# Taking the attention layer-norm statistics during the first expert pass and keeping them per token group until the attention streams use them

A Trainium2 kernel in raw Bass, reviewed for correctness before it was run.

## The reference

~~~python
import numpy as np
import jax
import jax.numpy as jnp
def _softmax(x, axis=-1):
    return jax.nn.softmax(x, axis=axis)
def _gelu(x):
    return jax.nn.gelu(x, approximate=True)
def _silu(x):
    return jax.nn.silu(x)
def _sigmoid(x):
    return jax.nn.sigmoid(x)
def _layernorm(x, axis=-1, eps=1e-05):
    m = jnp.mean(x, axis=axis, keepdims=True)
    v = jnp.var(x, axis=axis, keepdims=True)
    return (x - m) / jnp.sqrt(v + eps)
def _scatter_add(tgt, idx, src, axis=0):
    return tgt.at[idx].add(src)
def _segment_sum(src, seg, n):
    return jax.ops.segment_sum(src, seg, n)
kernel_name = 'mk_macaron_d1_jaxref_r8_043eac'
def setup_inputs(seed: int=0):
    np.random.seed(seed)
    _w = jnp.asarray
    def _L0_attn_setup():
        import jax, jax.numpy as jnp
        import numpy as np
        from jax import lax
        N_EMBD = 128
        N_HEAD = 16
        HEAD_DIM = N_EMBD // N_HEAD
        EPS = 1e-06
        B, T = (4, 256)
        def _feature_map(x):
            return jax.nn.elu(x) + 1.0
        key = jax.random.key(seed)
        ks = jax.random.split(key, 5)
        scale = 1.0 / np.sqrt(N_EMBD)
        return {'x': jax.random.normal(ks[0], (B, T, N_EMBD), jnp.float32), 'W_attn': jax.random.normal(ks[1], (N_EMBD, 3 * N_EMBD), jnp.float32) * scale, 'b_attn': jax.random.normal(ks[2], (3 * N_EMBD,), jnp.float32) * 0.01, 'W_proj': jax.random.normal(ks[3], (N_EMBD, N_EMBD), jnp.float32) * scale, 'b_proj': jax.random.normal(ks[4], (N_EMBD,), jnp.float32) * 0.01}
    _L0_attn_in = _L0_attn_setup()
    def _L0_ffn_setup():
        import jax, jax.numpy as jnp
        import numpy as np
        B, S = (4, 64)
        H = 128
        I = 352
        E = 8
        K = 2
        IS = 176
        key = jax.random.key(seed)
        ks = jax.random.split(key, 8)
        def init(k, shape, fan_in):
            return (jax.random.normal(k, shape, jnp.float32) / np.sqrt(fan_in)).astype(jnp.float32)
        return {'hidden_states': jax.random.normal(ks[0], (B, S, H), jnp.float32), 'gate_w': init(ks[1], (H, E), H), 'Wg': init(ks[2], (E, H, I), H), 'Wu': init(ks[3], (E, H, I), H), 'Wd': init(ks[4], (E, I, H), I), 'Sg': init(ks[5], (H, IS), H), 'Su': init(ks[6], (H, IS), H), 'Sd': init(ks[7], (IS, H), IS)}
    _L0_ffn_in = _L0_ffn_setup()
    _d = {'L0_attn_x': _L0_attn_in['x'], 'L0_attn_W_attn': _L0_attn_in['W_attn'], 'L0_attn_b_attn': _L0_attn_in['b_attn'], 'L0_attn_W_proj': _L0_attn_in['W_proj'], 'L0_attn_b_proj': _L0_attn_in['b_proj'], 'L0_ffn_gate_w': _L0_ffn_in['gate_w'], 'L0_ffn_Wg': _L0_ffn_in['Wg'], 'L0_ffn_Wu': _L0_ffn_in['Wu'], 'L0_ffn_Wd': _L0_ffn_in['Wd'], 'L0_ffn_Sg': _L0_ffn_in['Sg'], 'L0_ffn_Su': _L0_ffn_in['Su'], 'L0_ffn_Sd': _L0_ffn_in['Sd']}
    _x0 = _d['L0_attn_x']
    _d['L0_attn_x'] = jax.random.normal(jax.random.fold_in(jax.random.key(seed), 1), (32, 256, 128), dtype=_x0.dtype)
    del _x0
    return _d
def reference(L0_attn_x, L0_attn_W_attn, L0_attn_b_attn, L0_attn_W_proj, L0_attn_b_proj, L0_ffn_gate_w, L0_ffn_Wg, L0_ffn_Wu, L0_ffn_Wd, L0_ffn_Sg, L0_ffn_Su, L0_ffn_Sd):
    def _L0_attn_ref(x, W_attn, b_attn, W_proj, b_proj):
        import jax, jax.numpy as jnp
        import numpy as np
        from jax import lax
        N_EMBD = 128
        N_HEAD = 16
        HEAD_DIM = N_EMBD // N_HEAD
        EPS = 1e-06
        B, T = (4, 256)
        def _feature_map(x):
            return jax.nn.elu(x) + 1.0
        Bb, Tt, C = x.shape
        qkv = x @ W_attn + b_attn
        q, k, v = jnp.split(qkv, 3, axis=-1)
        def to_heads(t):
            return t.reshape(Bb, Tt, N_HEAD, HEAD_DIM).transpose(1, 0, 2, 3)
        q = _feature_map(to_heads(q))
        k = _feature_map(to_heads(k))
        v = to_heads(v)
        def step(carry, inp):
            kv, ksum = carry
            qt, kt, vt = inp
            kv = kv + kt[..., :, None] * vt[..., None, :]
            ksum = ksum + kt
            num = jnp.einsum('bhi,bhij->bhj', qt, kv)
            den = jnp.einsum('bhi,bhi->bh', qt, ksum)[..., None] + EPS
            return ((kv, ksum), num / den)
        init = (jnp.zeros((Bb, N_HEAD, HEAD_DIM, HEAD_DIM), x.dtype), jnp.zeros((Bb, N_HEAD, HEAD_DIM), x.dtype))
        _, y = lax.scan(step, init, (q, k, v))
        y = y.transpose(1, 0, 2, 3).reshape(Bb, Tt, C)
        return y @ W_proj + b_proj
    def _L0_ffn_ref(hidden_states, gate_w, Wg, Wu, Wd, Sg, Su, Sd):
        import jax, jax.numpy as jnp
        import numpy as np
        B, S = (4, 64)
        H = 128
        I = 352
        E = 8
        K = 2
        IS = 176
        b, s, h = hidden_states.shape
        x = hidden_states.reshape(-1, h)
        T = x.shape[0]
        logits = x @ gate_w
        top_v, top_i = jax.lax.top_k(logits, K)
        top_p = jax.nn.softmax(top_v, axis=-1)
        combine = jnp.zeros((T, E), x.dtype).at[jnp.arange(T)[:, None], top_i].add(top_p)
        g = jnp.einsum('th,ehi->tei', x, Wg)
        u = jnp.einsum('th,ehi->tei', x, Wu)
        d = jnp.einsum('tei,eih->teh', jax.nn.silu(g) * u, Wd)
        expert_out = jnp.einsum('te,teh->th', combine, d)
        shared = jax.nn.silu(x @ Sg) * (x @ Su) @ Sd
        return (expert_out + shared).reshape(b, s, h)
    x = L0_attn_x
    x = x + 0.5 * _L0_ffn_ref(_layernorm(x, axis=-1), L0_ffn_gate_w, L0_ffn_Wg, L0_ffn_Wu, L0_ffn_Wd, L0_ffn_Sg, L0_ffn_Su, L0_ffn_Sd)
    x = x + _L0_attn_ref(_layernorm(x, axis=-1), L0_attn_W_attn, L0_attn_b_attn, L0_attn_W_proj, L0_attn_b_proj)
    x = x + 0.5 * _L0_ffn_ref(_layernorm(x, axis=-1), L0_ffn_gate_w, L0_ffn_Wg, L0_ffn_Wu, L0_ffn_Wd, L0_ffn_Sg, L0_ffn_Su, L0_ffn_Sd)
    return x
_drawn_inputs = setup_inputs
def setup_inputs(seed=0):
    import zlib
    import numpy as np
    out = dict(_drawn_inputs(seed))
    spreads = {}
    factors = {'L0_attn_b_attn': 3.526, 'L0_attn_b_proj': 3.795}
    for name, (base, spread) in spreads.items():
        noise = np.random.default_rng([zlib.crc32(name.encode()), seed]).standard_normal(out[name].shape)
        drawn = base * np.exp(spread * noise) if base else spread * noise
        out[name] = jnp.asarray(drawn.astype(out[name].dtype))
    for name, factor in factors.items():
        out[name] = (out[name] * factor).astype(out[name].dtype)
    return out
~~~

## The kernel before

This version passed the check below.

Parts that the change does not touch are left out, as marked.

~~~python
import math
from contextlib import ExitStack
import concourse.bass as bass
from concourse import mybir
F32, F16, I32, U32 = mybir.dt.float32, mybir.dt.float16, mybir.dt.int32, mybir.dt.uint32
ALU = mybir.AluOpType
ACT = mybir.ActivationFunctionType
AX = mybir.AxisListType
P = 128
D = 128
E = 8
K = 2
FI = 352
FS = 176
B, S = 32, 256
T = B * S
TILE = P
NJ = 4
GT = NJ * TILE
NG = T // GT
HEADS, HD = 16, 8
BLK = 256
HALVES = BLK // P
NBLK = T * K // BLK + E
NC = 3
FP = NC * P
SC = 2
UNITS = SC
SW = FS // SC
REGION = T + BLK
ROWS = E * REGION + E * BLK
WORDS = 130
NOTOK = float(1 << 20)
SX, SWT, SH, SY, SBIAS = 10, 8, 2, 4, 10
SF = SX + SWT
ONE_ROW = 32
KAPPA = 1.0 / 0.3755206739412637 ** 2
R1, R2 = -3.3344031124410334, 4.997372853377801
EPS_LN, EPS_DEN = 1e-5, 1e-6
VD = HD + 1
KVW = HEADS * HD * VD
PHASES = 5
LAST = 4
MERGED = 12
COMPLETE = 10
XE = 4
ROWS_AHEAD = 4
def macaron(nc, x, w_attn, b_attn, w_proj, b_proj, gate_w, wg, wu, wd, sg, su, sd, out):
    ctx = ExitStack()
    with ctx:
        def sb(name, shape, dt=F32):
            return ctx.enter_context(nc.sbuf_tensor(name, shape, dt))
        def ps(name, shape, dt=F32):
            return ctx.enter_context(nc.psum_tensor(name, shape, dt))
        def sem(name):
            return ctx.enter_context(nc.semaphore(name))
        routed = nc.dram_tensor("routed_rows", (ROWS, WORDS), F32).ap()
        result = nc.dram_tensor("expert_results", (K * T, D), F32).ap()
        X = sb("X", [P, T // P * D])
        PR = sb("PR", [P, NG * NJ * K])
        WGU = sb("WGU", [P, 2, 2 * E * FP], F16)
        WG, WU = WGU[:, :, 0:E * FP], WGU[:, :, E * FP:2 * E * FP]
        WD = sb("WD", [P, 2, E * NC * D], F16)
        GW = sb("GW", [P, 2, E], F16)
        SGW = sb("SGW", [P, 2, FS], F16)
        SUW = sb("SUW", [P, 2, FS], F16)
        SDW = sb("SDW", [P, 2, SC * D], F16)
        AW = sb("AW", [P, 2, 3 * D], F16)
        PW = sb("PW", [P, 2, D], F16)
        WSIZE = E * NC * D
# ... lines 71 to 73 left out
        def reused(pattern, **sizes):
            n, at = 1, taken[0]
            for size in sizes.values():
                n *= size
            taken[0] += n
            return space[:, at:at + n].rearrange(pattern, **sizes)
        prod = sb("prod", [P, 2, KVW])
        small_w = prod[:, :, :].rearrange("p a w -> p (a w)")
        bias_f = sb("bias_f", [P, 4 * D])
        bias_l = sb("bias_l", [P, 4 * D], F16)
        bias = sb("bias", [P, 4 * D], F16)
        rows_a = sb("rows_a", [P, P], F16)
        rows_p = sb("rows_p", [P, P], F16)
        ident = sb("ident", [P, P], F16)
        ident32 = sb("ident32", [P, P])
        ident_y = sb("ident_y", [P, P])
        exp_shift = sb("exp_shift", [P, 1])
        before = sb("before", [P, P], F16)
        ones16 = sb("ones16", [P, P], F16)
        upto = sb("upto", [P, P])
        ones32 = sb("ones32", [P, P])
        expert_no = sb("expert_no", [P, NJ, E])
        block_no = sb("block_no", [P, NBLK])
        counts = sb("counts", [P, (NG + 1) * E])
        base_i = sb("base_i", [P, E], I32)
        region0 = sb("region0", [P, E])
        pad_rows = sb("pad_rows", [P, HALVES, WORDS])
        xn = sb("xn", [P, 2, NJ, D])
        stats = sb("stats", [P, 4, NJ, 6])
        mv = sb("mv", [P, 4, NJ, 2])
        var = sb("var", [P, 4, NJ])
        rstd = sb("rstd", [P, 4, NJ])
        shift = sb("shift", [P, 4, NJ])
        newton = sb("newton", [P, 4, NJ])
        row = [sb(f"row{v}", [P, NJ, WORDS]) for v in range(ROWS_AHEAD)]
        xT = [sb(f"xT{u}", [P, 2, GT], F16) for u in range(2)]
        lg = sb("lg", [P, NJ, E])
        top = sb("top", [P, NJ, E])
        which = sb("which", [P, NJ, E], U32)
        margin = sb("margin", [P, NJ])
        pick = sb("pick", [P, K, NJ, E])
        chosen = sb("chosen", [P, NJ, E], F16)
        posb = sb("posb", [P, NJ, E])
        pk = sb("pk", [P, K, NJ, E])
        th = sb("th", [P, NJ])
        idx = [sb(f"idx{v}", [P, K, NJ], U32) for v in range(ROWS_AHEAD)]
        ssil = sb("ssil", [SW, SC, GT])
        shT = sb("shT", [SW, 2, SC, GT], F16)
        nb = sb("nb", [P, (NG + 1) * E])
        nbi = sb("nbi", [P, (NG + 1) * E], I32)
        fresh = sb("fresh", [P, NG * E], F16)
        expert_step = sb("expert_step", [P, NG * E], F16)
        turned = sb("turned", [P, 2 * P], F16)
        offset = sb("offset", [P, NG * E + 1])
        offset_step = sb("offset_step", [P, NG * E], F16)
        offset_turned = sb("offset_turned", [P, P], F16)
        last_block = sb("last_block", [P, 1])
        past = sb("past", [P, NBLK], F16)
        eb = sb("eb", [P, NBLK])
        rowf = sb("rowf", [P, NBLK])
        block_row = sb("block_row", [P, NBLK])
# ... lines 135 to 146 left out
        YL = [reused("p (j k d) -> p j k d", j=NJ, k=K, d=D) for u in range(LAST)]
# ... lines 148 to 159 left out
        PSUM = ps("PSUM", [P, 8 * 512])
        def bank(n, m=1):
            return PSUM[:, 512 * n:512 * (n + m)]
        PT = bank(0).bitcast(F16)
        PL = [bank(1), bank(5)]
        PG = [bank(3), bank(4)]
        PS = [[(bank(2), bank(4)), (bank(3), bank(5))], [(bank(3), bank(4)), (bank(3), bank(4))]]
        HIDDEN = [bank(4, 2)[0:SW, :].rearrange("p (c t) -> p c t", c=SC),
                  bank(1, 2)[0:SW, :].rearrange("p (c t) -> p c t", c=SC)]
        PQKV = bank(3, 2).rearrange("p (a c) -> p a c", a=2)
        PT32 = bank(0)
        PXN = bank(7).rearrange("p (j d) -> p j d", j=NJ)
        POS = [bank(6), bank(2)]
        KV0 = (3 * 512 - KVW) // 2
        PKV = bank(5, 3)[:, KV0:KV0 + KVW]
        PE_T = bank(7).bitcast(F16)
        PE_Y = bank(6)
        PTAB = bank(7)
        SUM_BEFORE, SUM_ALL, SUM_UPTO = PTAB[:, 0:P], PTAB[:, P:P + 1], PTAB[:, P + 8:P + 9]
        SUM_OFFSET, SUM_EXPERT = PTAB[:, 256:256 + NBLK], PTAB[:, 384:384 + NBLK]
# ... lines 180 to 210 left out
        def wait(eng, s, v):
            if not isinstance(v, int) or v > 0:
                eng.wait_ge(s, v)
        def phase_end(eng, n):
            eng.drain().then_inc(s_phase, 1)
            eng.wait_ge(s_phase, PHASES * n)
        def pairs(eng, first, last, step, tail=2, head=2):
            for n in range(first, first + head):
                step(n, n % 2)
            with eng.Fori(0, (last - first - head - tail) // 2) as i:
                step(i * 2 + (first + head), 0)
                step(i * 2 + (first + head + 1), 1)
            for n in range(last - tail, last):
                step(n, n % 2)
        def fours(eng, first, last, step):
            for n in range(first, first + XE):
                step(n, n % XE)
            with eng.Fori(0, (last - first - 2 * XE) // XE) as i:
                for v in range(XE):
                    step(i * XE + (first + XE + v), v)
            for n in range(last - XE, last):
                step(n, n % XE)
# ... lines 233 to 251 left out
        def scattered(f, v):
            return 16 * K * NJ * (NG // ROWS_AHEAD + (NG // 2 if f and v < 2 else 0))
        def known(g):
            return 1 if g == 0 else 4 if g < 4 else 8 + (g - 4) // 4 * 4
        def weight_parts(w, b):
            if not isinstance(w, int) or w < 2:
                src = space[:, bass.ds(w * WSIZE + b * 2 * FI, 2 * FI)].rearrange("p (e i) -> p e i", e=2)
                return [([WGU[:, a, bass.ds(w * (E * FP) + b * 2 * FP, 2 * FP)].rearrange("p (e i) -> p e i", e=2)[:, :, 0:FI]
                          for a in range(2)], src)]
            v, e, q = expert_w[2].rearrange("p (e c h) -> p e c h", e=E, c=NC), slice(2 * b, 2 * b + 2), FI - 2 * P
            d = [WD[:, a, :].rearrange("p (e c h) -> p e c h", e=E, c=NC) for a in range(2)]
            return [([x[:, e, 0:NC - 1, :] for x in d], v[:, e, 0:NC - 1, :]), ([x[0:q, e, NC - 1, :] for x in d], v[0:q, e, NC - 1, :])]
        def cols(n, width, at=0, size=None):
            return bass.ds(n * width + at, width if size is None else size)
        def X3(n):
            return X[:, cols(n, GT)].rearrange("p (j d) -> p j d", j=NJ)
        block = ctx.enter_context(nc.Block())
        @block.sync
        def _(sp):
            def tokens(ap, g):
                return ap[g * GT:(g + 1) * GT, :].rearrange("(j p) d -> p j d", p=P)
            sp.dma_start(X3(0), tokens(x, 0)).then_inc(s_first_tokens, 16)
            sp.dma_start(X3(1), tokens(x, 1)).then_inc(s_first_tokens, 16)
            o = 0
            for w, n in ((gate_w, E), (sg, FS), (su, FS), (w_attn, 3 * D), (w_proj, D)):
# ... lines 277 to 285 left out
            for g in range(2, 4):
                sp.dma_start(X3(g), tokens(x, g)).then_inc(s_second_tokens, 16)
            for g in range(4, NG):
                sp.dma_start(X3(g), tokens(x, g)).then_inc(s_tokens, 16)
            for n, w in enumerate((wg, wu)):
                sp.dma_start(expert_w[n][:, 0:E * FI].rearrange("p (e i) -> p e i", e=E),
# ... lines 292 to 297 left out
            def pads(f):
# ... lines 299 to 302 left out
                for at in ends:
                    sp.dma_start(routed[bass.ds(at, BLK), :].rearrange("(p h) w -> p h w", p=P),
                                 pad_rows[:, :, :]).then_inc(s_padded, 16)
                sp.wait_ge(s_padded, 16 * (E * (f + 2)))
            def load_block(f):
                def step(n, v):
                    if isinstance(n, int) and n == (f + 1) * NBLK - 1:
                        sp.wait_ge(s_block_rows[v], (n - v) * (16 // XE))
                        sp.drain().then_inc(s_block_rows[v], 16)
                        return
                    m = n - f * NBLK
                    wait(sp, s_block_T, n - (XE - 1))
                    wait(sp, s_block_places, n - (XE - 1))
                    if isinstance(m, int) and m < XE:
                        at = first_rows[m]
                    else:
# ... lines 319 to 326 left out
            def store(g):
                sp.wait_ge(s_combined, g + (NG + 1))
                sp.dma_start(out[bass.ds(g * GT, GT), :].rearrange("(j p) d -> p j d", p=P), X3(g)).then_inc(s_stored, 16)
            def landed(f, g):
                if not isinstance(g, int):
# ... lines 332 to 382 left out
        def _(pool):
# ... lines 384 to 427 left out
            def scatter(n, u):
# ... lines 429 to 431 left out
                for k in range(K):
                    for j in range(NJ):
                        pool.indirect_dma_start(routed, bass.IndirectOffsetOnAxis(ap=idx[u][:, k, j:j + 1], axis=0),
                                                row[u][:, j, :], None).then_inc(s_scattered[u], 16)
            def results(n, u):
                if isinstance(n, int) and n in (NBLK - 1, 2 * NBLK - 1):
# ... lines 438 to 456 left out
            for f in range(2):
# ... lines 458 to 460 left out
                else:
                    def step(m, u, route, attend, ready, settle):
                        if attend:
                            pool.wait_ge(s_deviations, m + (NG + 3))
# ... lines 465 to 490 left out
        def _(act):
# ... lines 492 to 532 left out
            def tanh(n):
                act.wait_ge(s_margin, n + 1)
                act.activation(th[:, :], margin[:, :], ACT.Tanh, scale=0.5 * 2.0 ** -(SX + SWT)).then_inc(s_tanh, 1)
            def words(n, v, g, added=None):
                tanh(n)
                if added is not None:
# ... lines 539 to 564 left out
            def residual(m):
                act.activation(X[:, bass.ds((m + 1) * GT - GT, GT)], POS[1], ACT.Copy, scale=2.0 ** -(SY + SWT)).then_inc(s_attention_added, 1)
            def y_high(m):
                act.wait_ge(s_y_turned, m + 1)
# ... lines 569 to 607 left out
            def attention_weights():
# ... lines 609 to 612 left out
                act.activation(bias[:, :], bias_f[:, :], ACT.Copy, scale=2.0 ** SBIAS).then_inc(s_weights_high, 1)
            def first_ffn(n, v, i=None, b=None):
                u = v % 2
                edge = isinstance(n, int)
# ... lines 617 to 638 left out
                elif n == 14:
                    attention_weights()
            def streams(m, u, route, attend, ready, settle):
                n = m + NG
                if settle:
# ... lines 644 to 691 left out
        def _(pe):
# ... lines 693 to 696 left out
            def transpose_group(src, s):
# ... lines 698 to 700 left out
                mm.then_inc(s, 1)
            def transposes(n, u, m=None, ready=False):
                pe.wait_ge(s_norm_low, n + 1)
                if m is None:
# ... lines 705 to 754 left out
            def tables(f):
# ... lines 756 to 767 left out
                pe.matmul(SUM_OFFSET, offset_turned[:, :], past[:, :], start=True, stop=True).then_inc(s_block_sums, 1)
            def down(n, m=None):
                pe.wait_ge(s_shared_low, n + 1)
                if m is None:
# ... lines 772 to 788 left out
            def qkv_products(m, q, a):
                j = 2 * q + a
                if q == 0:
                    pe.wait_ge(s_xaT, m + 1)
                    if not isinstance(m, int) or m > 2:
                        pe.wait_ge(s_shared_hidden, (m + (NG - 2)) * UNITS)
                    else:
# ... lines 796 to 822 left out
            def project(m):
                if not isinstance(m, int) or m > 1:
                    pe.wait_ge(s_shared_added, m + (NG - 1))
                else:
# ... lines 827 to 846 left out
            def read_number(m, v):
                pe.reg_load([numbers[v]], exp_i[0:1, bass.ds(m, 1)])
            def number(v):
                return pe.snap(numbers[v], min_val=0, max_val=E - 1)
            def block_gate_up(n, u, e, ahead=None, v=0):
                pe.wait_ge(s_block_T, n + 1)
                wait(pe, s_block_hidden, n - 1)
                for W, o in ((WG, 0), (WU, NC * BLK)):
                    if o and ahead is not None:
                        read_number(ahead, v)
                    for c in range(NC):
                        w = [W[:, a, bass.ds(e * FP + c * P, P)] for a in range(2)]
                        at = 1536 * u + o + c * BLK
                        mm = product(PSUM[:, at:at + BLK], w, [eT[u][:, 0, :], eT[u][:, 1, :]])
                mm.then_inc(s_block_products, 1)
            def block_down(n, u, e):
                pe.wait_ge(s_block_low, n + 1)
                wait(pe, s_block_results, n)
                for h in range(HALVES):
                    t = slice(h * P, (h + 1) * P)
                    for c in range(NC):
                        w = [WD[:, a, bass.ds(e * (NC * D) + c * D, D)] for a in range(2)]
                        mm = product(PE_Y[:, h * D:(h + 1) * D], [ehT[u][:, 0, c, t], ehT[u][:, 1, c, t]], w,
                                     start=(c == 0), stop=(c == NC - 1))
                mm.then_inc(s_block_out, 1)
            def experts(f):
                n0, n1 = f * NBLK, (f + 1) * NBLK
                PASS = 2 * XE
                def step(m, v, e, turn=True, down=True, read=True):
                    n, u, w = m + n0, v % 2, (v + 1) % XE
                    if turn:
                        block_transposes(n + 1, w)
                    block_gate_up(n, u, e[v], m + 1 if read else None, w)
                    if read:
                        e[w] = number(w)
# ... lines 882 to 903 left out
            pe.wait_ge(s_constants, 1)
            def first_ffn(n, v, i=None, b=None):
                u = v % 2
                edge = isinstance(n, int)
                positions(n)
                if not edge or 0 < n < NG - 1:
                    transposes(n + 1, (v + 1) % 4)
                gates(n, u)
                ups(n, u)
                if edge and n == 0:
                    transposes(1, 1)
                if not edge or n < NG - 1:
                    logits(n + 1, 1 - u)
                if edge and n == 1:
                    pe.wait_ge(s_weights_low, 2)
                if edge and n == NG - 1:
                    tables(0)
                if not edge or n > 0:
                    down(n - 1)
                if not edge or 0 < n < NG - 1:
                    keep_warm(6)
            def streams(m, u, route, attend, ready, settle):
                n = m + NG
                if settle:
                    last = isinstance(m, int) and m >= NG - 1
                    if last:
                        pe.wait_ge(s_shared_hidden, (n - 1) * UNITS)
# ... lines 931 to 939 left out
                if attend:
                    running_sums(m + 1, 1, 0)
                if ready:
                    attention_transposes(m + 2)
                    for a in range(2):
# ... lines 945 to 947 left out
                if route:
                    transposes(n, u, m, ready)
                if ready:
                    for a in range(2):
                        qkv_products(m + 2, 1, a)
                if isinstance(m, int) and m == NG:
                    tables(1)
                if settle:
                    if isinstance(m, int) and m == NG:
                        pe.wait_ge(s_shared_added, n - 1)
                        down(n - 1, m - 1)
                    else:
                        down(n - 1, m)
                if ready:
                    running_sums(m + 2, 0, 0)
                if route:
# ... lines 964 to 968 left out
                if route:
                    positions(n, (m + 2) * NJ + 1 if ready else 0)
            ffn[0] = 0
            transposes(0, 0)
# ... lines 973 to 976 left out
            phase_end(pe, 1)
            experts(0)
            phase_end(pe, 2)
            ffn[0] = 1
            streams_of(pe, streams)
            phase_end(pe, 3)
            experts(1)
            phase_end(pe, 4)
        @block.vector
        def _(dve):
            def low(dst, src, high, scale):
                return dve.scalar_tensor_tensor(out=dst, in0=src, scalar=float(2 ** scale), in1=high,
                                                op0=ALU.mult, op1=ALU.subtract)
            def e3(ap, n):
                return ap.rearrange("p (e i) -> p e i", e=E)[:, :, 0:n]
            dve.memset(WGU[:, :, :].rearrange("p a (e i) -> p (a e) i", e=2 * E)[:, :, FI:FP], 0.0)
            for a in range(2):
                dve.memset(WD[FI - 2 * P:P, a, :].rearrange("p (e c h) -> p e c h", e=E, c=NC)[:, :, NC - 1, :], 0.0)
            dve.drain().then_inc(s_weights_low, 1)
            def expert_weights(w, b, done):
                dve.wait_ge(s_weights_high, done)
                for dst, src in weight_parts(w, b):
                    low(dst[1], src, dst[0], SWT)
            def moments(slot, g):
                xs = X3(g)
                for j in range(NJ):
                    dve.bn_stats(stats[:, slot, j, :], xs[:, j, :])
                dve.drain()
                for j in range(NJ):
                    dve.bn_aggr(mv[:, slot, j, :], stats[:, slot, j, :])
            def deviations(count, first=0, last=2):
                q = slice(first, last)
                v, y, a, h = var[:, q, :], rstd[:, q, :], newton[:, q, :], shift[:, q, :]
                dve.drain()
                dve.tensor_scalar(v, mv[:, q, :, 1], EPS_LN, KAPPA * 2.0 ** (-2 * SX), ALU.add, ALU.mult)
                dve.drain()
                dve.tensor_scalar(y.bitcast(I32), v.bitcast(I32), -0.5, float(0x5f3759df), ALU.mult, ALU.add)
                dve.drain()
                dve.tensor_tensor(a, y, y, ALU.mult)
                dve.drain()
                dve.tensor_tensor(a, a, v, ALU.mult)
                dve.drain()
                dve.scalar_tensor_tensor(out=h, in0=a, scalar=R1, in1=a, op0=ALU.add, op1=ALU.mult)
                dve.drain()
                dve.scalar_tensor_tensor(out=y, in0=h, scalar=R2, in1=y, op0=ALU.add, op1=ALU.mult)
                dve.drain()
                dve.tensor_tensor(a, y, y, ALU.mult)
                dve.drain()
                dve.scalar_tensor_tensor(out=a, in0=a, scalar=-0.5 / KAPPA, in1=v, op0=ALU.mult, op1=ALU.mult)
                dve.drain()
                dve.scalar_tensor_tensor(out=y, in0=a, scalar=1.5, in1=y, op0=ALU.add, op1=ALU.mult)
                dve.drain()
                dve.scalar_tensor_tensor(out=shift[:, q, :], in0=mv[:, q, :, 0], scalar=-1.0, in1=y, op0=ALU.mult,
                                         op1=ALU.mult).then_inc(s_deviations, count)
            def choose(n, u, g):
                wait(dve, s_row_words, n)
                dve.wait_ge(s_logits, n + 1)
                dve.tensor_reduce(lg[:, :, :], PL[ffn[0]][:, 0:NJ * 2 * E].rearrange("p (j b e) -> p j e b", j=NJ, b=2), AX.X, ALU.add)
                dve.drain()
                for j in range(NJ):
                    dve.max(top[:, j, :], lg[:, j, :])
# ... lines 1038 to 1077 left out
            def tables(f):
                dve.tensor_scalar(nb[:, :], counts[:, :], float(BLK - 1), None, ALU.add)
                dve.drain()
                dve.tensor_copy(nbi[:, :], nb[:, :])
# ... lines 1082 to 1093 left out
                dve.drain()
                dve.tensor_scalar(past[:, :], block_no[:, :], last_block[:, 0:1], None, ALU.is_ge)
                dve.tensor_tensor(offset_step[:, :], offset[:, 1:NG * E + 1], offset[:, 0:NG * E], ALU.subtract).then_inc(s_offsets, 1)
                dve.wait_ge(s_offsets_turned, f + 1)
                dve.tensor_copy(offset_turned[:, :], PT[:, 2 * P:3 * P]).then_inc(s_offsets_T, 1)
                dve.wait_ge(s_block_sums, f + 1)
                dve.scalar_tensor_tensor(out=rowf[:, :], in0=SUM_OFFSET, scalar=float(BLK), in1=block_row[:, :],
                                         op0=ALU.mult, op1=ALU.add)
                dve.tensor_scalar(eb[:, :], SUM_EXPERT, float(E - 1), None, ALU.min)
                dve.drain()
                dve.tensor_copy(row_i[:, :], rowf[:, :]).then_inc(s_tables, 1)
                dve.tensor_copy(exp_i[:, 0:NBLK], eb[:, :])
                dve.tensor_copy(counts[:, 0:E], region0[:, :])
            def block_mult(n, u):
                dve.wait_ge(s_block_silu, n + 1)
                at = 1536 * u + NC * BLK
                dve.scalar_tensor_tensor(out=eh32[u][:, :], in0=PSUM[:, at:at + NC * BLK], scalar=2.0 ** (SH - SX - SWT),
                                         in1=esil[u][:, :], op0=ALU.mult, op1=ALU.mult).then_inc(s_block_hidden, 1)
            def block_in(n, v, m):
                dve.wait_ge(s_block_turned, n + 1)
                dve.tensor_copy(eT[v % 2][:, :, :], PE_T[:, 0:2 * BLK].rearrange("p (a t) -> p a t", a=2)).then_inc(s_block_T, 1)
                dve.scalar_tensor_tensor(out=places[:, cols(m, HALVES)], in0=xe[v][:, :, WORDS - 1], scalar=eb[:, bass.ds(m, 1)],
                                         in1=xe[v][:, :, WORDS - 2], op0=ALU.not_equal, op1=ALU.add).then_inc(s_block_places, 1)
            def block_low(n, u):
                dve.wait_ge(s_block_high, n + 1)
                low(ehT[u][:, 1, :, :], eh32[u][:, :].rearrange("p (c t) -> p c t", c=NC), ehT[u][:, 0, :, :], 0
                    ).then_inc(s_block_low, 1)
            def experts(f):
                n0, n1 = f * NBLK, (f + 1) * NBLK
                def step(n, v, ahead=True, merge=None):
                    u = v % 2
                    if ahead:
                        block_in(n + 1, (v + 1) % XE, n + 1 - n0)
                    if merge is not None:
                        combine_part(f, *merge, 0)
                    block_low(n - 1, 1 - u)
                    block_mult(n, u)
                    if merge is not None:
                        dve.drain()
                        combine_part(f, *merge, 1)
                block_in(n0, 0, 0)
                block_in(n0 + 1, 1, 1)
                block_mult(n0, 0)
                block_in(n0 + 2, 2, 2)
                block_low(n0, 0)
                block_mult(n0 + 1, 1)
                with dve.Fori(0, LAST) as i:
                    for b in range(XE):
                        step(i * XE + (n0 + 2 + b), (2 + b) % XE)
                with dve.Fori(0, MERGED // LAST) as i:
                    for g in range(LAST):
                        for b in range(XE):
                            step(i * (LAST * XE) + (n0 + LAST * XE + 2 + g * XE + b), (2 + b) % XE, merge=(i * LAST + g, g, b))
                for b in range(XE):
                    step(n0 + (LAST + MERGED) * XE + 2 + b, (2 + b) % XE, merge=(MERGED, 0, b))
                step(n1 - 2, 2, ahead=False)
                block_low(n1 - 2, 0)
                dve.drain().then_inc(s_block_T, 1)
                dve.drain().then_inc(s_block_hidden, 1)
                dve.drain().then_inc(s_block_low, 1)
                dve.drain().then_inc(s_block_places, 1)
            def combine_part(f, g, u, j, k):
                if j == 0 and k == 0:
                    dve.wait_ge(s_YL[u], (g - u) * (16 // LAST) + (16 + f * (16 * NG // LAST)))
                x1 = X3(g)[:, j, :]
                last = dve.scalar_tensor_tensor(out=x1, in0=YL[u][:, j, k, :], scalar=PR[:, cols(g, NJ * K, j * K + k, 1)],
                                                in1=x1, op0=ALU.mult, op1=ALU.add)
                if j == NJ - 1 and k == K - 1:
                    last.then_inc(s_combined, 1)
            def combine_rest(f, g):
                for k in range(K):
                    for j in range(NJ):
                        combine_part(f, g, g % LAST, j, k)
                    dve.drain()
            def features(m, q):
# ... lines 1169 to 1180 left out
            def divide(m):
                dve.drain()
                dve.tensor_scalar(rden[:, :, :], num[:, :, :, HD], EPS_DEN * 4.0 ** SF, None, ALU.add)
                dve.drain()
                dve.reciprocal(rden[:, :, :], rden[:, :, :])
# ... lines 1186 to 1201 left out
            def attention_weights():
# ... lines 1203 to 1208 left out
                dve.drain()
                dve.tensor_scalar(bias_l[:, :], bias_l[:, :], is_row[:, 1:2], None, ALU.mult)
                dve.drain()
                dve.scalar_tensor_tensor(out=bias[:, :], in0=bias[:, :], scalar=is_row[:, 0:1], in1=bias_l[:, :],
# ... lines 1213 to 1215 left out
                dve.memset(rows_a[ONE_ROW:ONE_ROW + 1, :], 2.0 ** (SF - SBIAS))
            def first_ffn(n, v, i=None, b=None):
                u = v % 2
                edge = isinstance(n, int)
                if edge and n == 0:
                    place(0, 0, 0)
                    deviations(3, 1, 4)
                if edge and n == 1:
                    down_weights()
                if edge and n == NG - 1:
                    ends()
                    tables(0)
                shared(n, 0)
                shared(n, 1)
                if edge and n == 0:
                    row_low(1, 1)
                    dve.wait_ge(s_tokens, 16 * (NG - 4))
                    moments(0, 4)
                if not edge or n < NG - 1:
                    choose(n + 1, (v + 1) % 4, n + 1)
                if edge and n == 0:
                    place(1, 1, 1)
                    moments(1, 5)
                if not edge or n < NG - 2:
                    row_low(n + 2, (v + 2) % 4)
                if not edge or 0 < n < NG - 1:
                    place(n + 1, (v + 1) % 4, n + 1)
                if not edge or n > 0:
                    shared_add(n - 1, n - 1)
                if edge and n == 1:
                    moments(2, 6)
                    moments(3, 7)
                if not edge:
                    moments(b, n + 6)
                if (edge and n == 1) or b == 3:
                    deviations(4, 0, 4)
                shared_low(n)
                if not edge:
                    expert_weights(i, b, i * 4 + (b + 2))
                elif 10 <= n < 14:
                    expert_weights(2, n - 10, n)
                elif n == 14:
                    attention_weights()
            ffn[0] = 0
            moments(0, 0)
            deviations(1, 0, 1)
            moments(1, 1)
            dve.wait_ge(s_gates_high, 1)
            o = 0
            for w, n in ((GW, E), (SGW, FS), (SUW, FS)):
                last = low(w[:, 1, :], small_w[:, o:o + n], w[:, 0, :], SWT)
                o += n
            last.then_inc(s_gates_low, 1)
            row_low(0, 0)
            dve.wait_ge(s_constants, 1)
            dve.tensor_copy(counts[:, 0:E], region0[:, :])
            dve.wait_ge(s_second_tokens, 32)
            moments(2, 2)
            moments(3, 3)
            choose(0, 0, 0)
            groups(dve, first_ffn)
            shared_add(NG - 1, NG - 1)
            phase_end(dve, 1)
            experts(0)
            moments(1, 0)
            deviations(1)
            phase_end(dve, 2)
            def streams(m, u, route, attending, ready, settle):
                n = m + NG
                end = isinstance(m, int) and m == NG
                if route:
                    dve.wait_ge(s_attention_added, m + 1)
                    moments(0, m)
                if (route or ready) and not (isinstance(m, int) and m == -2):
                    deviations(1)
                if settle:
                    shared(n - 1, 0)
                if attending:
                    attend(m + 1, 0, 1)
                if settle:
                    shared(n - 1, 1)
                if settle:
                    if attending:
                        dve.wait_ge(s_running_sums, (m + 1) * NJ + 3)
                    place(n - 1, 1 - u, m - 1)
                if attending:
                    attend(m + 1, 1, 0)
                if settle:
                    if end:
                        ends()
                        tables(1)
                    shared_low(n - 1)
                if ready:
                    features(m + 2, 0)
                if ready and not (isinstance(m, int) and m == NG - 3):
                    moments(1, m + 3)
                if isinstance(m, int) and m < 1:
                    combine_rest(0, m + (MERGED + 3))
                if attending:
                    attend(m + 1, 1, 1)
                if ready:
                    features(m + 2, 1)
                if attending:
                    divide(m + 1)
                if settle:
                    shared_add(n - 1, m - 1)
                if route:
                    choose(n, u, m)
                if attending:
                    y_low(m + 1)
                if ready:
                    attend(m + 2, 0, 0)
            ffn[0] = 1
            for u in range(2):
                dve.tensor_scalar(row[u][:, :, WORDS - 2], row[u][:, :, WORDS - 2], float(-K * (T - 2 * GT)), None, ALU.add)
            streams_of(dve, streams)
            phase_end(dve, 3)
            experts(1)
            phase_end(dve, 4)
            for g in range(MERGED + 1, NG):
                combine_rest(1, g)
_INS = ['L0_attn_x', 'L0_attn_W_attn', 'L0_attn_b_attn', 'L0_attn_W_proj', 'L0_attn_b_proj', 'L0_ffn_gate_w',
        'L0_ffn_Wg', 'L0_ffn_Wu', 'L0_ffn_Wd', 'L0_ffn_Sg', 'L0_ffn_Su', 'L0_ffn_Sd']
def kernel(**inputs):
    import numpy as _np
    import concourse.bacc as _bacc
    from concourse import mybir as _mybir
    from concourse.bass_utils import run_bass_kernel_spmd as _run
    nc = _bacc.Bacc("TRN2", target_bir_lowering=False, num_devices=1)
    arrays, args = {}, []
    for name in _INS:
# ... lines 1347 to 1350 left out
        args.append(nc.dram_tensor(f"in_{name}_dram", a.shape, _mybir.dt.from_np(a.dtype), kind="ExternalInput").ap())
    args.append(nc.dram_tensor("out_0_dram", (T, D), _mybir.dt.float32, kind="ExternalOutput").ap())
    macaron(nc, *args)
    r = _run(nc, [arrays], core_ids=[0])
    return r.results[0]["out_0_dram"].reshape(B, S, D)
~~~

## The change

The mean and variance that the attention layer norm needs are taken as each token group receives its expert results, while the Vector engine is already running the first expert pass. Each merged step adds both expert results for one 128-token tile, runs `bn_stats` and `bn_aggr` on it, and after the fourth tile copies the group's moments into `kept_mv`. The three groups combined later, in the first stream steps, get their moments there. The stream loop then replaces a full statistics pass per group with a small copy from `kept_mv` into `mv` slot 1.

~~~diff
--- before.py
+++ after.py
@@ -100,8 +100,9 @@
         pad_rows = sb("pad_rows", [P, HALVES, WORDS])
         xn = sb("xn", [P, 2, NJ, D])
         stats = sb("stats", [P, 4, NJ, 6])
         mv = sb("mv", [P, 4, NJ, 2])
+        kept_mv = sb("kept_mv", [P, NG, NJ, 2])
         var = sb("var", [P, 4, NJ])
         rstd = sb("rstd", [P, 4, NJ])
         shift = sb("shift", [P, 4, NJ])
         newton = sb("newton", [P, 4, NJ])
@@ -1003,8 +1004,12 @@
                     dve.bn_stats(stats[:, slot, j, :], xs[:, j, :])
                 dve.drain()
                 for j in range(NJ):
                     dve.bn_aggr(mv[:, slot, j, :], stats[:, slot, j, :])
+            def kept(g):
+                return kept_mv[:, bass.ds(g, 1), :, :].rearrange("p a j c -> p (a j) c")
+            def keep_moments(g):
+                dve.tensor_copy(kept(g), mv[:, 1, :, :])
             def deviations(count, first=0, last=2):
                 q = slice(first, last)
                 v, y, a, h = var[:, q, :], rstd[:, q, :], newton[:, q, :], shift[:, q, :]
                 dve.drain()
@@ -1121,15 +1126,31 @@
             def experts(f):
                 n0, n1 = f * NBLK, (f + 1) * NBLK
                 def step(n, v, ahead=True, merge=None):
                     u = v % 2
+                    first = f == 0 and merge is not None
+                    if first:
+                        combine_part(f, *merge, 0)
                     if ahead:
                         block_in(n + 1, (v + 1) % XE, n + 1 - n0)
-                    if merge is not None:
+                    if first:
+                        dve.drain()
+                        combine_part(f, *merge, 1)
+                    elif merge is not None:
                         combine_part(f, *merge, 0)
                     block_low(n - 1, 1 - u)
+                    if first:
+                        g, _, j = merge
+                        dve.drain()
+                        dve.bn_stats(stats[:, 1, j, :], X3(g)[:, j, :])
                     block_mult(n, u)
-                    if merge is not None:
+                    if first:
+                        dve.drain()
+                        dve.bn_aggr(mv[:, 1, j, :], stats[:, 1, j, :])
+                        if j == NJ - 1:
+                            dve.drain()
+                            keep_moments(g)
+                    elif merge is not None:
                         dve.drain()
                         combine_part(f, *merge, 1)
                 block_in(n0, 0, 0)
                 block_in(n0 + 1, 1, 1)
@@ -1276,9 +1297,9 @@
             groups(dve, first_ffn)
             shared_add(NG - 1, NG - 1)
             phase_end(dve, 1)
             experts(0)
-            moments(1, 0)
+            dve.tensor_copy(mv[:, 1, :, :], kept(0))
             deviations(1)
             phase_end(dve, 2)
             def streams(m, u, route, attending, ready, settle):
                 n = m + NG
@@ -1306,12 +1327,15 @@
                         tables(1)
                     shared_low(n - 1)
                 if ready:
                     features(m + 2, 0)
-                if ready and not (isinstance(m, int) and m == NG - 3):
-                    moments(1, m + 3)
                 if isinstance(m, int) and m < 1:
                     combine_rest(0, m + (MERGED + 3))
+                    moments(1, m + (MERGED + 3))
+                    dve.drain()
+                    keep_moments(m + (MERGED + 3))
+                if ready and not (isinstance(m, int) and m == NG - 3):
+                    dve.tensor_copy(mv[:, 1, :, :], kept(m + 3))
                 if attending:
                     attend(m + 1, 1, 1)
                 if ready:
                     features(m + 2, 1)
~~~

## The check

The check is the build for the chip, then a run in the instruction-level simulator with its race detector on. The run must end, and the outputs must be finite and agree with the reference within bounds. The ways it can end:

A. it passes
B. a data race: two accesses to the same memory (SBUF, PSUM or DRAM) that nothing orders, a PSUM bank conflict among them
C. a semaphore race: a wait that different increments can meet, or an increment or clear that is not ordered with a wait and can change what the wait sees
D. deadlock or hang: instructions wait on each other for ever, whether the build finds the cycle, the simulator stops, or the run times out
E. NaN or inf turns up in an output or on the way
F. wrong values: finite, but they differ from the reference by more than the check allows
G. a read of memory that was never written or still holds another tile's data, or an access out of bounds
H. the build refuses the kernel: no space, an operand or instruction that the hardware rules do not allow, or a check of the builder such as low-precision accumulation
I. the chip stops the program with an error

## The review, before the run

The constants are NG = 16, NBLK = 72, LAST = 4, MERGED = 12 and NJ = XE = 4.

**Coverage of `kept_mv`.**
- The `Fori` over `MERGED // LAST` = 3 trips of four groups writes groups 0 to 11. The static tail with `merge=(MERGED, 0, b)` writes group 12.
- `streams` at m = -2, -1, 0 writes groups 13, 14 and 15.
- Reads are `kept(0)` after `experts(0)`, then `kept(m + 3)` for m = -2 to 12, which are groups 1 to 15.
- Group 13 is written at m = -2 and read at m = 10. Group 15 is written at m = 0 and read at m = 12. No slot is read before it is written.

**Values.** X receives the shared expert in phase 1, which `phase_end(dve, 1)` closes. Both routed results for tile j are added in the step that takes its statistics. In the code shown, nothing writes X3(g) again until `residual(g)` in the streams. The old `moments(1, m + 3)` therefore read the same numbers.

**Vector read-after-write, in order, within a merged step.**
- `combine_part(.., 0)`, `block_in`, `dve.drain()`, `combine_part(.., 1)`: the second in-place add sees the first.
- `block_low`, `dve.drain()`, `bn_stats`: X is settled.
- `block_mult`, `dve.drain()`, `bn_aggr`: stats are settled.
- For j = 3 another `dve.drain()` comes before `keep_moments(g)`.
- In `streams`, `combine_rest` ends with a drain, `moments` drains inside, and a drain precedes `keep_moments`.
- `deviations` opens with a drain, so the copy into `mv[:, 1]` is visible to it.

**Write after read.** At m = -2, -1, 0, `keep_moments` reads `mv[:, 1]` and the next instruction, `dve.tensor_copy(mv[:, 1, :, :], kept(m + 3))`, overwrites it with no drain between. Both are in the in-order Vector queue, and the later write cannot overtake the earlier read. A detector that demands a drain even here would flag it. The earlier `bn_aggr` write is separated from this copy by a drain.

**Slot 1 in the expert pass.** In the visible code `mv` and `stats` are touched only by the Vector engine. The last first-FFN `deviations` is behind `phase_end(dve, 1)`. `rstd` and `shift`, which feed the normalisation, are not written by the new steps.

**Semaphores.** No increment is added or removed. `s_combined` still rises once per group, on j = 3, k = 1. `s_deviations` counts are unchanged.

**The moved wait.** This place deserves the least trust. For f = 0 the wait on `s_YL[u]` now comes before `block_in(n + 1)` instead of after it.
- Group g is first combined at step n = 18 + 4g. Up to that group at most 4(g + 1) + 7 = 4g + 11 blocks have been opened, so its last block is 4g + 10 = n - 8, in line with `COMPLETE = 10`.
- At the wait the Vector engine has done `block_in(n)`, `block_low(n - 2)` and `block_mult(n - 1)`. Block n - 8 can be computed and scattered without `block_in(n + 1)`.
- The loader of block k waits for `s_block_T` at k - 3. Before, it could reach k = n + 5 = 4g + 23; now it can reach 4g + 22.
- Only an order on the sync queue that puts load 4g + 23 ahead of the YL load for group g would now deadlock. That order would have stalled the old kernel at every group. The natural place is after load 4g + 18.
- The sync lines are not shown, so this is not fully closed.

**Build.** `kept_mv` costs 512 bytes per partition. `kept(g)` gives [P, 4, 2], matching `mv[:, 1, :, :]`. The run-time `bass.ds` offset and following rearrange have precedents in `X3`. `bn_stats` already took a run-time X slice. A few more run-time offsets are used in the merged loop.

**Numerics.** The same instructions run on the same fp32 data, and the extra copies keep fp32.

Chances: A 82, B 5, C 1, D 6, E 1, F 2, G 1, H 2, I 0.

Forecast: A

## The result

The version failed with a data race.

~~~text
RaceCondition: Single-core race (core 0)
WRITE(mv) without proper synchronization with prior op READ(mv) which is DVE instruction #1099, but this WRITE is only synchronized with DVE instructions through #1098.
Prior Instruction I-12661 : DVE TensorCopy out=[dt.float32@kept_mv_set+104:[[128, 128], [1, 8]]] in=[dt.float32@mv_set+8:[[32, 128], [1, 8]]] 
Current Instruction I-12662 : DVE TensorCopy out=[dt.float32@mv_set+8:[[32, 128], [1, 8]]] in=[dt.float32@kept_mv_set+8:[[128, 128], [1, 8]]] 
~~~

## The repair

A later version passed the same check. Against the failing version:

~~~diff
--- before.py
+++ after.py
@@ -1327,18 +1327,19 @@
                         tables(1)
                     shared_low(n - 1)
                 if ready:
                     features(m + 2, 0)
                 if isinstance(m, int) and m < 1:
                     combine_rest(0, m + (MERGED + 3))
                     moments(1, m + (MERGED + 3))
                     dve.drain()
                     keep_moments(m + (MERGED + 3))
+                    dve.drain()
                 if ready and not (isinstance(m, int) and m == NG - 3):
                     dve.tensor_copy(mv[:, 1, :, :], kept(m + 3))
                 if attending:
                     attend(m + 1, 1, 1)
                 if ready:
                     features(m + 2, 1)
                 if attending:
                     divide(m + 1)
                 if settle:
~~~

## Why

The fault lies between the last line of one branch in `streams` and the first line of the next:

- `keep_moments(m + (MERGED + 3))` runs `dve.tensor_copy(kept(g), mv[:, 1, :, :])`, which reads `mv` slot 1.
- `dve.tensor_copy(mv[:, 1, :, :], kept(m + 3))` follows and writes the same slot.

No drain or semaphore wait stands between them. `if ready and not (...)` is Python and emits nothing.

The offsets in the message fix the trip. `kept_mv` holds NG × NJ × 2 = 16 × 4 × 2 = 128 values per partition, so a group is 8 values.

- The prior instruction writes `kept_mv_set+104`; 104 / 8 = 13, the group number. `m + (MERGED + 3)` = m + 15 = 13 gives m = -2.
- The current instruction reads `kept_mv_set+8`, group 1. `m + 3` = 1 also gives m = -2.
- Both name `mv_set+8`. A slot of `mv` is NJ × 2 = 8 values, so this is slot 1, all of it, on 128 partitions.

At m = -2 the order on the Vector engine is:

1. `combine_rest` and `moments(1, 13)`, whose `bn_aggr` calls write slot 1.
2. `dve.drain()`, which orders those writes before what follows.
3. The copy of slot 1 into `kept_mv` group 13. The tool counts this read as DVE instruction #1099.
4. The copy of group 1 into slot 1. The tool says it is "only synchronized with DVE instructions through #1098".

The last drain in this stretch precedes the read, so it cannot cover it. The detector did not count program order on the Vector engine as synchronization for this write after a read. The hazard is on `mv`; the two `kept_mv` ranges are different groups.

The old code shown had no such pair on slot 1. It refilled slot 1 with `moments(1, m + 3)`, which has a drain between `bn_stats` and `bn_aggr`. The change made slot 1 a staging place for two owners in a row: first the late group, then the group that the next `deviations` needs.

The repair adds one `dve.drain()` after `keep_moments` in that branch. The write in step 4 then starts from a point where the read has finished. This is a real ordering of the two instructions, so it is a cure. It covers every trip where `m < 1` holds and both copies are issued. The repair diff contains nothing else. In particular the earlier `s_YL` wait, the split expert step and the semaphore counts stay as they were, and the later version passed with them.

In the expert pass the same slot is handed over safely. After `keep_moments(g)` for groups 0 to 11 the next writer is a `bn_aggr` of the next merged step, and that step has drains before it; for group 12 it is the copy of `kept(0)`, after the drains that end `experts(0)`.

Not settled: which printed line is #1098, whether m = -1 and m = 0 would have been reported too, and whether the undrained order would have given any wrong number. Only this one report is printed. Copying the late group from another `mv` slot might also remove the conflict; not run.

## On a chip

Nothing shown demonstrates harm on a chip. The Trainium skill's "DVE: scalar operands, raw-bit mode, write accounting and state across instructions" page calls the Vector queue in-order. Its "VectorE: DVE Perf Modes" page reports stale data without a semaphore for a same-engine read after a write, but it gives no measurement for a write after a read. An overwrite by the later copy before the earlier one has read looks unlikely, yet neither the pages nor the runs rule it out.

## The review in hindsight

The review found the exact pair and then dismissed it. It wrote that `keep_moments` reads `mv[:, 1]`, that the next copy overwrites it "with no drain between", and that "A detector that demands a drain even here would flag it."

The step that went wrong is "Both are in the in-order Vector queue, and the later write cannot overtake the earlier read." That answers a question about hardware order. The check asks whether something orders the two accesses. The review assumed that queue order counts for a write after a read and closed the point with no line of code, giving B a chance of 5.

The code pointed the other way. `deviations` puts a drain between all its dependent steps. The visible consecutive `moments` calls, such as `moments(2, 6)` and `moments(3, 7)`, use different slots. The refill that this copy replaced had a drain inside it. For the new pair the review itself found no drain, while every read after a write that it listed has a drain between the two.

The review instead gave its least trust to the moved `s_YL` wait. The repaired version keeps that wait and passed, so that concern was unfounded. The rest, including the coverage of `kept_mv`, the reads after writes and the counts, is consistent with the repaired version passing.

## What to carry to other kernels

When a change reuses a scratch slot on one engine, check the write that follows the last read as well as the read that follows the last write. This race detector reported a same-engine write directly after a read of the same bytes, so for each such pair on the Vector engine look for a drain, or a wait that shows the read complete, between the two instructions; one placed before the read does not cover it. Replacing a long routine with a bare copy can also remove a drain that the routine contained, so look for what the old code ordered by the way.
